# A change to a kernel

A Trainium2 kernel in Tile. Each change is traced through the code before it is run; then its result is given, and at the end why.

## The inputs

From the reference program:

~~~python
kernel_name = 'mk_perceiver_d4_seqx_r4_96a312'
~~~

The reference program's inputs, by name, type and shape:

~~~text
x: float32 [8, 64, 256]
ctx_512: float32 [8, 1601, 128]
L0_xattn_ln1_g: float32 [256]
L0_xattn_ln1_b: float32 [256]
L0_xattn_ln2_g: float32 [256]
L0_xattn_ln2_b: float32 [256]
L0_xattn_a1_wq: float32 [16, 256, 32]
L0_xattn_a1_wk: float32 [16, 256, 32]
L0_xattn_a1_wv: float32 [16, 256, 32]
L0_xattn_a1_li1_w: float32 [512, 256]
L0_xattn_a1_li1_b: float32 [256]
L0_xattn_a1_lnx_g: float32 [256]
L0_xattn_a1_lnx_b: float32 [256]
L0_xattn_a1_lny_g: float32 [256]
L0_xattn_a1_lny_b: float32 [256]
L0_xattn_a1_ln3_g: float32 [256]
L0_xattn_a1_ln3_b: float32 [256]
L0_xattn_a1_li2_w: float32 [256, 1024]
L0_xattn_a1_li2_b: float32 [1024]
L0_xattn_a1_li3_w: float32 [1024, 256]
L0_xattn_a1_li3_b: float32 [256]
L0_xattn_a2_wq: float32 [16, 256, 32]
L0_xattn_a2_wk: float32 [16, 128, 32]
L0_xattn_a2_wv: float32 [16, 128, 32]
L0_xattn_a2_li1_w: float32 [512, 256]
L0_xattn_a2_li1_b: float32 [256]
L0_xattn_a2_lnx_g: float32 [256]
L0_xattn_a2_lnx_b: float32 [256]
L0_xattn_a2_lny_g: float32 [128]
L0_xattn_a2_lny_b: float32 [128]
L0_xattn_a2_ln3_g: float32 [256]
L0_xattn_a2_ln3_b: float32 [256]
L0_xattn_a2_li2_w: float32 [256, 1024]
L0_xattn_a2_li2_b: float32 [1024]
L0_xattn_a2_li3_w: float32 [1024, 256]
L0_xattn_a2_li3_b: float32 [256]
L0_attn_Wqkv: float32 [256, 768]
L0_attn_bqkv: float32 [768]
L0_attn_Wo: float32 [256, 256]
L0_attn_bo: float32 [256]
L0_attn_gamma: float32 [256]
L0_attn_beta: float32 [256]
L0_ffn_Wg: float32 [256, 8]
L0_ffn_W1: float32 [8, 256, 352]
L0_ffn_W2: float32 [8, 256, 352]
L0_ffn_W3: float32 [8, 352, 256]
L0_ffn_Ws1: float32 [256, 704]
L0_ffn_Ws2: float32 [256, 704]
L0_ffn_Ws3: float32 [704, 256]
L1_xattn_Wq: float32 [256, 256]
L1_xattn_bq: float32 [256]
L1_xattn_Wk: float32 [128, 256]
L1_xattn_bk: float32 [256]
L1_xattn_Wv: float32 [128, 256]
L1_xattn_bv: float32 [256]
L1_attn_time_decay: float32 [256]
L1_attn_time_first: float32 [256]
L1_attn_time_mix_k: float32 [256]
L1_attn_time_mix_v: float32 [256]
L1_attn_time_mix_r: float32 [256]
L1_attn_Wk: float32 [256, 256]
L1_attn_Wv: float32 [256, 256]
L1_attn_Wr: float32 [256, 256]
L1_attn_Wo: float32 [256, 256]
L1_ffn_w_router: float32 [256, 8]
L1_ffn_w1: float32 [8, 256, 1024]
L1_ffn_w2: float32 [8, 1024, 256]
L1_ffn_bias: float32 [1, 1, 256]
L2_xattn_Wq: float32 [256, 1024]
L2_xattn_Wk: float32 [128, 1024]
L2_xattn_Wv: float32 [128, 1024]
L2_xattn_Wo: float32 [1024, 256]
L2_xattn_bo: float32 [256]
L2_attn_Wq: float32 [256, 256]
L2_attn_Wk: float32 [256, 256]
L2_attn_Wv: float32 [256, 256]
L2_attn_Wu: float32 [256, 256]
L2_attn_bu: float32 [256]
L2_ffn_gate_w: float32 [8, 256]
L2_ffn_w1: float32 [8, 256, 256]
L2_ffn_b1: float32 [8, 256]
L2_ffn_w2: float32 [8, 256, 256]
L2_ffn_b2: float32 [8, 256]
L2_ffn_w3: float32 [8, 256, 256]
L2_ffn_b3: float32 [8, 256]
L2_ffn_sw1: float32 [256, 256]
L2_ffn_sb1: float32 [256]
L2_ffn_sw2: float32 [256, 256]
L2_ffn_sb2: float32 [256]
L2_ffn_sw3: float32 [256, 256]
L2_ffn_sb3: float32 [256]
L3_xattn_Wq: float32 [256, 256]
L3_xattn_Wkv: float32 [512, 128]
L3_xattn_Wo: float32 [256, 256]
L3_attn_Wq: float32 [256, 256]
L3_attn_bq: float32 [256]
L3_attn_Wk: float32 [256, 256]
L3_attn_bk: float32 [256]
L3_attn_Wv: float32 [256, 256]
L3_attn_bv: float32 [256]
L3_attn_Wd: float32 [256, 256]
L3_attn_bd: float32 [256]
L3_ffn_gate_w: float32 [16, 256]
L3_ffn_w_gate_up: float32 [16, 256, 256]
L3_ffn_w_down: float32 [16, 128, 256]
L3_ffn_shared_w_gate: float32 [704, 256]
L3_ffn_shared_w_up: float32 [704, 256]
L3_ffn_shared_w_down: float32 [256, 704]
L3_ffn_shared_gate_w: float32 [1, 256]
~~~

## The kernel

This version passes the check below. Parts that the changes do not touch are left out, as marked.

~~~python
from contextlib import ExitStack
import numpy as np
import concourse.bacc as bacc
import concourse.bass as bass
import concourse.tile as tile
from concourse import mybir
from concourse._compat import with_exitstack
from concourse.bass_utils import run_bass_kernel_spmd
F32 = mybir.dt.float32
AF = mybir.ActivationFunctionType
ALU = mybir.AluOpType
AX = mybir.AxisListType
PSUM = bass.MemoryType.PSUM
P = 128
B, S, C = 8, 64, 256
NT = B * S
NI = NT // P
H = 16
M, CY = 1601, 128
KT = (M + P - 1) // P
# ... lines 21 to 24 left out
def _rows(w):
    k, n = w.shape
    kc = -(-k // P)
    if kc * P != k:
        w = np.concatenate([w, np.zeros((kc * P - k, n), w.dtype)], 0)
    return np.ascontiguousarray(w.reshape(kc, P, n).transpose(1, 0, 2)).reshape(P, kc * n)
def _heads(w):
    return np.ascontiguousarray(w.transpose(1, 0, 2)).reshape(w.shape[1], -1)
# ... lines 33 to 41 left out
def _v_slots(w, d):
    order = [h for pair in _slot_heads(d) for h in pair]
    return np.ascontiguousarray(w.reshape(*w.shape[:-1], H, d)[..., order, :]).reshape(w.shape)
def _o_slots(w, d):
    pairs = _slot_heads(d)
    per = P // d
    order = [pairs[sh * per + s][hh] for sh in range(len(pairs) // per) for hh in range(2) for s in range(per)]
    return np.ascontiguousarray(w.reshape(H, d, -1)[order]).reshape(w.shape)
def _wk_slots(w, d):
    hpc = P // d
    out = np.zeros((P, H, CY), w.dtype)
    for h in range(H):
        r = (h % hpc) * d
        out[r : r + d, h, :] = w[:, h * d : (h + 1) * d].T
    return out.reshape(P, H * CY)
def _wv_slots(w, d):
    hpc = P // d
    out = np.zeros((CY, H, P), w.dtype)
    for h in range(H):
        r = (h % hpc) * d
        out[:, h, r : r + d] = w[:, h * d : (h + 1) * d]
# ... lines 63 to 68 stand in the diff
    p = np.arange(P)
    parts = {}
    parts["ident"] = np.eye(P)
# ... lines 72 to 77 stand in the diff
    pos = np.arange(S, dtype=np.float32)
    sign = np.where(p % 2 == 0, -1.0, 1.0)[:, None]
    inv = (np.float32(1.0) / np.float32(10000.0) ** (np.arange(0, 16, 2, dtype=np.float32) / np.float32(16))).astype(np.float32)
    ang = (pos[:, None] * inv[None, :]).astype(np.float32).astype(np.float64)
    a0 = ang[:, (p % 16) // 2].T
    a0 = np.concatenate([a0] * 4, 1)
    parts["r0c"], parts["r0s"] = np.cos(a0), np.sin(a0) * sign
    th = (np.float32(1.0) / np.float32(10000.0) ** (np.arange(P, dtype=np.float32) / np.float32(P))).astype(np.float32)
    ang = (pos[:, None] * th[None, :]).astype(np.float32).astype(np.float64)
    a2 = [ang[:, (c * P + p) // 2].T for c in (0, 0, 1, 1)]
    parts["r2c"] = np.concatenate([np.cos(a) for a in a2], 1)
    parts["r2s"] = np.concatenate([np.sin(a) * sign for a in a2], 1)
    at, n = {}, 0
    for k, v in parts.items():
        at[k] = (n, v.shape[1])
        n += v.shape[1]
    return np.ascontiguousarray(np.concatenate([np.asarray(v, np.float32) for v in parts.values()], 1)), at
def _layout(z):
    a = {}
    a["x"] = np.ascontiguousarray(z["x"].reshape(NI, P, C).transpose(1, 0, 2)).reshape(P, NI * C)
    ctx = z["ctx_512"]
    pad = np.concatenate([ctx, np.zeros((B, KT * P - M, CY), ctx.dtype)], 1)
    pad = np.concatenate([pad, np.ones((B, KT * P, 1), ctx.dtype)], 2)
    a["cn"] = np.ascontiguousarray(pad.reshape(B, KT, P, CY + 1).transpose(0, 2, 1, 3)).reshape(B, P, KT * (CY + 1))
    a["ct"] = np.ascontiguousarray(ctx.transpose(0, 2, 1))
    f = "L0_xattn_"
    for s, short in ((f + "a1_", "a1"), (f + "a2_", "a2")):
        a[short + "wq"] = _rows(_heads(z[s + "wq"]))
        if short == "a1":
            a["a1wk"] = _rows(_heads(z[s + "wk"]))
            a["a1wv"] = _rows(_v_slots(_heads(z[s + "wv"]), 32))
        else:
            a["a2wk"] = _wk_slots(_heads(z[s + "wk"]), 32)
            a["a2wv"] = _wv_slots(_heads(z[s + "wv"]), 32)
        a[short + "li1"] = _rows(_o_slots(z[s + "li1_w"], 32) if short == "a1" else z[s + "li1_w"])
        a[short + "li2"] = _rows(z[s + "li2_w"])
        a[short + "li3"] = _rows(z[s + "li3_w"])
    w = z["L0_attn_Wqkv"]
    wq, wk, wv = w[:, :C], w[:, C : 2 * C], w[:, 2 * C :]
    a["b0q"] = np.concatenate([_rows(wq), _rows(_swap(wq))], 1)
    a["b0k"] = np.concatenate([_rows(wk), _rows(_swap(wk))], 1)
    a["b0vo"] = np.concatenate([_rows(_v_slots(wv, 16)), _rows(_o_slots(z["L0_attn_Wo"], 16))], 1)
    f = "L0_ffn_"
    a["f0g"] = _rows(z[f + "Wg"])
    a["f0up"] = np.stack([np.concatenate([_rows(u), _rows(v)], 1) for u, v in zip(z[f + "W1"], z[f + "W2"])])
    a["f0dn"] = np.stack([_rows(u) for u in z[f + "W3"]])
    a["f0s1"], a["f0s2"], a["f0s3"] = _rows(z[f + "Ws1"]), _rows(z[f + "Ws2"]), _rows(z[f + "Ws3"])
    f = "L1_xattn_"
    a["x1q"] = _rows(z[f + "Wq"])
    a["x1kv"] = np.concatenate([_rows(np.ascontiguousarray(z[f + "Wk"].T)), z[f + "Wv"]], 1)
    f = "L1_attn_"
    t = {k: _rows(np.ascontiguousarray(z[f + k].T)) for k in ("Wk", "Wv", "Wr", "Wo")}
    a["r1a"] = np.concatenate([t["Wk"], t["Wv"]], 1)
    a["r1b"] = np.concatenate([t["Wr"], t["Wo"]], 1)
    a["f1g"] = _rows(z["L1_ffn_w_router"])
    a["f1up"] = np.stack([_rows(u) for u in z["L1_ffn_w1"]])
    a["f1dn"] = np.stack([_rows(u) for u in z["L1_ffn_w2"]])
    f = "L2_xattn_"
    a["x2q"] = _rows(z[f + "Wq"])
    a["x2k"] = _wk_slots(z[f + "Wk"], 64)
    a["x2v"] = _wv_slots(z[f + "Wv"], 64)
    a["x2o"] = _rows(z[f + "Wo"])
    f = "L2_attn_"
    wq, wk = (np.ascontiguousarray(z[f + k].T) for k in ("Wq", "Wk"))
    wv, wu = (np.ascontiguousarray(z[f + k].T) for k in ("Wv", "Wu"))
    a["b2q"] = np.concatenate([_rows(wq), _rows(_swap(wq))], 1)
    a["b2k"] = np.concatenate([_rows(wk), _rows(_swap(wk))], 1)
    a["b2vo"] = np.concatenate([_rows(_v_slots(wv, 16)), _rows(_o_slots(wu, 16))], 1)
    f = "L2_ffn_"
    a["f2g"] = _rows(np.ascontiguousarray(z[f + "gate_w"].T))
    a["f2w"] = np.stack([
        np.concatenate([_rows(u), _rows(v), _rows(d)], 1)
        for u, v, d in zip(z[f + "w1"], z[f + "w3"], z[f + "w2"])
    ])
    a["f2s"] = np.concatenate([_rows(z[f + k]) for k in ("sw1", "sw3", "sw2")], 1)
# ... lines 153 to 161 stand in the diff
    a["b3vo"] = np.concatenate([_rows(_v_slots(z[f + "Wv"], 16)), _rows(_o_slots(z[f + "Wd"], 16))], 1)
    f = "L3_ffn_"
    gates = np.concatenate([z[f + "gate_w"], z[f + "shared_gate_w"]], 0)
    a["f3g"] = _rows(np.ascontiguousarray(gates.T))
    a["f3w"] = np.stack([
        np.concatenate([_rows(u), _rows(d)], 1) for u, d in zip(z[f + "w_gate_up"], z[f + "w_down"])
    ])
    for k, s in (("f3s1", "shared_w_gate"), ("f3s2", "shared_w_up"), ("f3s3", "shared_w_down")):
        a[k] = _rows(np.ascontiguousarray(z[f + s].T))
    cols = {}
    for s in ("a1", "a2"):
        for k in ("lnx_g", "lnx_b", "lny_g", "lny_b", "ln3_g", "ln3_b", "li2_b"):
            cols[f"{s}{k}"] = z[f"L0_xattn_{s}_{k}"]
    bq = z["L0_attn_bqkv"]
    cols["b0q"], cols["b0k"] = bq[:C], bq[C : 2 * C]
    cols["b0qs"], cols["b0ks"] = _swap(bq[:C]), _swap(bq[C : 2 * C])
    cols["x1bq"], cols["x1bk"] = z["L1_xattn_bq"], z["L1_xattn_bk"]
    for k in ("time_decay", "time_first", "time_mix_k", "time_mix_v", "time_mix_r"):
        cols[k] = z["L1_attn_" + k]
    cols["f2b1"], cols["f2b3"] = z["L2_ffn_b1"].reshape(-1), z["L2_ffn_b3"].reshape(-1)
# ... lines 182 to 184 left out
    at, n, parts = {}, 0, []
    for k, v in cols.items():
        c = _pcol(v)
        at[k] = (n, c.shape[1])
        n += c.shape[1]
        parts.append(c)
    a["cols"] = np.ascontiguousarray(np.concatenate(parts, 1))
    rows = {
# ... lines 193 to 196 left out
        "f1b": "L1_ffn_bias", "x2o": "L2_xattn_bo", "b2u": "L2_attn_bu", "f2sb2": "L2_ffn_sb2", "b3d": "L3_attn_bd",
    }
    rows = {k: z[v].reshape(C) for k, v in rows.items()}
    rows["b0v"], rows["b3v"] = _v_slots(bq[2 * C :], 16), _v_slots(z["L3_attn_bv"], 16)
    a["rows"] = np.ascontiguousarray(np.stack(list(rows.values())))
    a["const"], cat = _constants()
    return a, at, {k: i for i, k in enumerate(rows)}, cat
@with_exitstack
def perceiver(ctx: ExitStack, tc: tile.TileContext, d, col_at, row_at, const_at, out):
    nc = tc.nc
    keep = ctx.enter_context(tc.tile_pool(name="keep", bufs=1))
    wpool = ctx.enter_context(tc.tile_pool(name="w", bufs=6))
    rpool = ctx.enter_context(tc.tile_pool(name="r", bufs=4))
    nat = ctx.enter_context(tc.tile_pool(name="nat", bufs=3))
    small = ctx.enter_context(tc.tile_pool(name="small", bufs=4))
    tpool = ctx.enter_context(tc.tile_pool(name="t", bufs=2))
    X = keep.tile([P, NI, C], F32, tag="X", name="X")
    nc.sync.dma_start(X.rearrange("p i c -> p (i c)"), d["x"])
    const = keep.tile([P, d["const"].shape[1]], F32, tag="const", name="const")
    nc.sync.dma_start(const, d["const"])
    cols = keep.tile([P, d["cols"].shape[1]], F32, tag="cols", name="cols")
# ... lines 218 to 222 left out
    def K(name):
        n, w = const_at[name]
        return const[:, n : n + w]
    def col(name, c=0):
        n, _ = col_at[name]
        return cols[:, n + c : n + c + 1]
    ident = K("ident")
    def weight(name, e=None):
        src = d[name] if e is None else d[name][e]
        n = src.shape[1]
        assert n <= WSLOT, (name, n)
        t = wpool.tile([P, WSLOT], F32, tag="w", name=f"w_{name}_{e}")
        nc.sync.dma_start(t[:, :n], src)
        return t[:, :n]
    def chunks(w, n):
        return w.rearrange("p (k n) -> p k n", n=n)
# ... lines 239 to 244 left out
    def evac(dst, src):
        turn[0] ^= 1
        if turn[0]:
            nc.scalar.copy(dst, src)
        else:
            nc.vector.tensor_copy(dst, src)
# ... lines 251 to 258 left out
    def normed(src, name="xn"):
        dst = nat.tile([P, NI, C], F32, tag="nat", name=name)
        for i in range(NI):
            normed_tile(dst[:, i, :], src[:, i, :])
        return dst
    def bc_rows(r):
        return r.unsqueeze(1).to_broadcast([P, NI, C])
    def transposed(ps, src, *affines):
        pairs = affines or (None,)
        dsts = [tpool.tile([P, C // P, NT], F32, tag="T", name="T") for _ in pairs]
        for c in range(C // P):
            t = ps.tile([P, 512], F32, tag="ps", name="pst")
            for i in range(NI):
                nc.tensor.transpose(t[:, i * P : (i + 1) * P], src[:, i, c * P : (c + 1) * P], ident)
            for dst, pair in zip(dsts, pairs):
                if pair is None:
                    evac(dst[:, c, :], t)
                else:
                    nc.vector.tensor_scalar(dst[:, c, :], t, col(pair[0], c), col(pair[1], c), ALU.mult, ALU.add)
        return dsts if affines else dsts[0]
    def lin_T(ps, w, src, n, done, size=None):
        kc = src.shape[1]
        for c in range(-(-n // P)):
            m = min(P, n - c * P)
            t = ps.tile([P, 512], F32, tag="ps", name="psl")
            for k in range(kc):
                nc.tensor.matmul(t[:m, :NT], w[:, k, c * P : c * P + m], src[:, k, :], start=k == 0, stop=k == kc - 1)
            done(c, t[:m, :NT])
    def lin_nat(ps, w, srcT, done):
        kc, n = w.shape[1], w.shape[2]
        for i in range(NI):
            t = ps.tile([P, 512], F32, tag="ps", name="psn")
            for k in range(kc):
                nc.tensor.matmul(t[:, :n], srcT[:, k, i * P : (i + 1) * P], w[:, k, :], start=k == 0, stop=k == kc - 1)
            done(i, t[:, :n])
# ... lines 294 to 305 left out
    def self_pools(key):
        return (
            tc.tile_pool(name="ps", bufs=4, space=PSUM), tc.tile_pool(name="psS", bufs=1, space=PSUM),
            tc.tile_pool(name="psO", bufs=1, space=PSUM), tc.tile_pool(name=key, bufs=2),
        )
    def turned_tile(ps, pool, src, *affines):
        t = ps.tile([P, 512], F32, tag="ps", name="pst")
# ... lines 313 to 315 left out
        for n, pair in enumerate(affines or (None,)):
            dst = pool.tile([P, C // P, P], F32, tag=f"xT{n}", name="xT")
# ... lines 318 to 329 left out
    def self_attention(ps, psS, psO, pool, begin, project, wv, wo, dim, done, bv=None, future=False):
# ... lines 331 to 334 left out
        hm = nhp * 2
# ... lines 336 to 345 left out
        def values(i):
            src = st[i]["src"]
            pv = ps.tile([P, 512], F32, tag="ps", name="psv")
            for k in range(src.shape[1]):
                nc.tensor.matmul(pv[:, : H * dim], src[:, k, :], wv[:, k, :], start=k == 0, stop=k == src.shape[1] - 1)
            for b in range(2):
                half = slice(b * S, (b + 1) * S)
                v3 = lambda x: x[half, : H * dim].rearrange("p (j x) -> p j x", x=2 * dim)
                dst = vzs[i % 3][half, :, b, : 2 * dim]
# ... lines 355 to 361 left out
        def score(i):
            qz, kT = st[i]["qz"], st[i]["kT"]
            x = psS.tile([P, 1024], F32, tag="S", name="psS")
            for c in range(nch):
                for hp in range(nhp):
                    for b in range(2):
                        tok = slice(b * S, (b + 1) * S)
                        for g in range(2):
                            rows = slice(g * 64, g * 64 + 64)
                            at = g * 512 + (c * nhp + hp) * P + b * S
                            pair = qz[rows, 2 * c + b, 2 * hp : 2 * hp + 2, :].rearrange("p h s -> p (h s)")
                            nc.tensor.matmul(x[:, at : at + S], pair, kT[rows, c, tok], start=True, stop=True)
            x3 = x.rearrange("p (j s) -> p j s", s=S)
# ... lines 375 to 377 left out
            pr = pool.tile([P, 16, S], F32, tag="pr", name="pr")
# ... lines 379 to 395 left out
            pT = pool.tile([P, 8, P], F32, tag="pT", name="pT")
            for g, eng in ((0, nc.scalar.copy), (1, nc.vector.tensor_copy)):
                t = ps.tile([P, 512], F32, tag="ps", name="psp")
# ... lines 399 to 426 left out
            t = ps.tile([P, 512], F32, tag="ps", name="pso")
# ... lines 428 to 432 left out
            oT = pool.tile([P, nsh * 2, P], F32, tag="oT", name="oT")
# ... lines 434 to 438 left out
        def leave(i):
            oT = st[i]["oT"]
            t = ps.tile([P, 512], F32, tag="ps", name="psn")
            n = nsh * 2
            for k in range(n):
                nc.tensor.matmul(t[:, :C], oT[:, k, :], wo[:, k, :], start=k == 0, stop=k == n - 1)
            done(i, t[:, :C])
            st[i].clear()
        wavefront(begin, enter, score, turn, answer, turn_out, leave)
    def rope_qk(ps, pool, xT, wq, wk, rope, shift=None):
        a = ps.tile([P, 512], F32, tag="ps", name="psq")
        u = ps.tile([P, 512], F32, tag="ps", name="psw")
# ... lines 451 to 464 left out
    def spread(pool, q, hm, nch):
        n = hm.shape[1]
        qz = pool.tile([P, nch * 2, n, S], F32, tag="qz", name="qz")
# ... lines 468 to 475 left out
    HALF = ((0, 7), (7, KT))
    FLASH = {mybir.EngineType.PE, mybir.EngineType.Activation, mybir.EngineType.DVE}
# ... lines 478 to 481 left out
    def load_T(pool, b):
        t = pool.tile([P, M], F32, tag="ct", name="ct")
        nc.sync.dma_start(t, d["ct"][b])
        return t
    def keys(kt):
        return min(P, M - kt * P)
    def flash(ps, psS, psO, pool, tiles):
        units = [(t, n) for t in range(len(tiles)) for n in range(2)]
        st = [dict() for _ in tiles]
        un = [dict() for _ in units]
        later = []
        def scores(u):
            t, n = units[u]
            tl, s = tiles[t], st[t]
            if n == 0:
                s["nm"] = small.tile([P, 4], F32, tag="nm", name="nm", bufs=6)
            nm = s["nm"]
            lo, hi = HALF[n][0] * P, min(M, HALF[n][1] * P)
            x = psS.tile([P, 1024], F32, tag="S", name="psS")
            for at in range(lo, hi, 512):
                to = min(at + 512, hi)
                tl["scores"](at, to, x[:, at - lo : to - lo])
            nc.vector.tensor_reduce(nm[:, n : n + 1], x[:, : hi - lo], AX.X, ALU.max, negate=True)
            if tl.get("shift") is not None:
                nc.vector.tensor_scalar(nm[:, n : n + 1], nm[:, n : n + 1], tl["shift"], tl["shift"], ALU.subtract, ALU.add)
            if n == 1:
                nc.vector.tensor_tensor(nm[:, 2:3], nm[:, 0:1], nm[:, 1:2], ALU.min)
            un[u]["x"] = x
        def weigh(u):
            t, n = units[u]
            nm = st[t]["nm"]
            lo, hi = HALF[n][0] * P, min(M, HALF[n][1] * P)
            pr = pool.tile([P, 7 * P], F32, tag="P", name="P", bufs=3)
            nc.scalar.activation(pr[:, : hi - lo], un[u]["x"][:, : hi - lo], AF.Exp, bias=nm[:, 2 * n : 2 * n + 1])
            if n == 1:
                nc.scalar.activation(nm[:, 3:4], nm[:, 0:1], AF.Exp, bias=nm[:, 2:3], scale=-1.0)
            un[u]["pr"] = pr
        def turned(u):
            t, n = units[u]
            k0, k1 = HALF[n]
            pr = un[u]["pr"]
            pT = pool.tile([P, 7, P], F32, tag="pT", name="pT", bufs=3)
            for g, eng in ((k0, nc.scalar.copy), (k0 + 4, nc.vector.tensor_copy)):
                kts = list(range(g, min(g + 4, k1)))
                x = ps.tile([P, 512], F32, tag="ps", name="psp")
                for j, kt in enumerate(kts):
                    nc.tensor.transpose(x[: keys(kt), j * P : (j + 1) * P], pr[:, (kt - k0) * P : (kt - k0) * P + keys(kt)], ident)
                whole = [kt for kt in kts if keys(kt) == P]
                m = len(whole)
                eng(pT[:, g - k0 : g - k0 + m, :], x[:, : m * P].rearrange("p (j x) -> p j x", x=P))
                if m < len(kts):
                    eng(pT[: keys(kts[-1]), g - k0 + m, :], x[: keys(kts[-1]), m * P : (m + 1) * P])
            un[u]["pT"] = pT
        def summed(u):
            t, n = units[u]
            tl, s = tiles[t], st[t]
            if n == 0:
                s["oa"] = psO.tile([P, 512], F32, tag="oa", name="psav")
            oa = s["oa"]
            tl["av"](oa[:, n * CO : (n + 1) * CO], un[u]["pT"], range(*HALF[n]))
            un[u].clear()
            if n == 0:
                s["u0"] = pool.tile([P, CO], F32, tag="u0", name="u0")
                return
            u0 = s["u0"]
            nc.scalar.activation(u0, oa[:, :CO], AF.Copy, scale=s["nm"][:, 3:4])
            u1 = pool.tile([P, CO + 1], F32, tag="u1", name="u1")
            nc.vector.tensor_tensor(u1[:, :CO], oa[:, CO : 2 * CO], u0, ALU.add)
            nc.vector.reciprocal(u1[:, CO : CO + 1], u1[:, CY : CY + 1])
            more = tl["done"](u1[:, :CY], u1[:, CO : CO + 1])
            if more:
                later.append(more)
        n = len(units)
        with tc.manual_schedule(engines=FLASH):
# ... lines 556 to 558 left out
                    for f in tiles[units[i + 2][0]].get("before", {}).get(units[i + 2][1], ()):
# ... lines 560 to 573 left out
    def flash_pools(key):
        return (
            tc.tile_pool(name="ps", bufs=2, space=PSUM), tc.tile_pool(name="psS", bufs=2, space=PSUM),
            tc.tile_pool(name="psO", bufs=2, space=PSUM), tc.tile_pool(name=key + "f", bufs=2),
        )
    def cross_attention(ps, psS, psO, pool, qT, wk, wv, dim, scale, outT, ln=None):
# ... lines 580 to 583 left out
        cns, cts, qks, oTs, os = {}, {}, {}, {}, {}
        def fetch(b):
            cns[b] = load_nat(pool, b)
            if not ln:
                cts[b] = load_T(pool, b)
# ... lines 589 to 604 left out
        def turn_context(b, g):
            if g == 0:
                cts[b] = pool.tile([P, M], F32, tag="ct", name="ct")
            kts = list(range(g, min(g + 4, KT)))
            t = ps.tile([P, 512], F32, tag="ps", name="psc")
# ... lines 610 to 613 left out
        def ask(b, g):
            if g == 0:
                qks[b] = pool.tile([P, H * S], F32, tag="qk", name="qk")
            t = ps.tile([P, 512], F32, tag="ps", name="psqk")
            for j in range(8):
                h = 8 * g + j
                nc.tensor.matmul(t[:, j * S : (j + 1) * S], wk3[:, h, :], qT[:, h // hpc, b * S : (b + 1) * S], start=True, stop=True)
            nc.scalar.activation(qks[b][:, g * 512 : (g + 1) * 512], t, AF.Copy, scale=scale)
        def answer(b):
            t = ps.tile([P, 512], F32, tag="ps", name="pso")
            for c in range(nch):
                for hh in range(hpc):
                    h = c * hpc + hh
                    nc.tensor.matmul(
                        t[:, c * S : (c + 1) * S], wv3[:, h, :], oTs[b][:, h * S : (h + 1) * S], start=hh == 0, stop=hh == hpc - 1
                    )
            nc.vector.tensor_copy(outT[:, :, b * S : (b + 1) * S], t[:, : nch * S].rearrange("p (c s) -> p c s", s=S))
        def turn_out(b, g):
            if g == 0:
                oTs[b] = pool.tile([P, H * S], F32, tag="oT", name="oT")
            t = ps.tile([P, 512], F32, tag="ps", name="psot")
            for j in range(4):
                nc.tensor.transpose(t[:, j * P : (j + 1) * P], os[b, g][:, j, :], ident)
            dst = oTs[b][:, g * 512 : (g + 1) * 512]
            if ln:
                nc.scalar.activation(dst, t, AF.Identity, bias=col(ln[1]), scale=col(ln[0]))
            else:
                nc.scalar.copy(dst, t)
        def tile_of(b, j):
            g = j // 4
            def scores(lo, hi, t):
                nc.tensor.matmul(t, qks[b][:, j * P : (j + 1) * P], cts[b][:, lo:hi], start=True, stop=True)
            def av(t, pT, kts):
                for kt in kts:
                    n = keys(kt)
                    nc.tensor.matmul(t, pT[:n, kt - kts[0], :], cns[b][:n, kt, :], start=kt == kts[0], stop=kt == kts[-1])
# ... lines 650 to 658 left out
            before = {0: [], 1: []}
            if b + 1 < B:
                at = {(0, 1): [lambda: fetch(b + 1)], (6, 0): [lambda: ask(b + 1, 0)], (6, 1): [lambda: ask(b + 1, 1)]}
                if ln:
                    at[1, 1] = [lambda: center(b + 1)]
                    at[2, 1] = [lambda: square(b + 1)]
                    for g4 in range(4):
                        at[4 + g4 // 2, g4 % 2] = [lambda g4=g4: turn_context(b + 1, 4 * g4)]
                for n in range(2):
                    before[n] = at.get((j, n), [])
            return dict(scores=scores, av=av, done=done, before=before)
        fetch(0)
        if ln:
            center(0)
            square(0)
            for g4 in range(4):
                turn_context(0, 4 * g4)
# ... lines 676 to 681 stand in the diff
        for i in range(NI):
            for k in range(C // P):
                nc.tensor.matmul(t[:, i * n : (i + 1) * n], srcT[:, k, i * P : (i + 1) * P], w[:, k, :], start=k == 0, stop=k == C // P - 1)
        lg = pool.tile([P, NI, n], F32, tag="lg", name="lg")
        nc.vector.tensor_copy(lg, t[:, : NI * n].rearrange("p (i n) -> p i n", n=n))
        return lg
    def wide_e(x, e):
        return x.unsqueeze(2).to_broadcast([P, NI, e])
    def softmax_e(pool, lg, e):
        sc = pool.tile([P, NI, e], F32, tag="sc", name="sc")
        m = pool.tile([P, NI], F32, tag="gm", name="gm")
        nc.vector.tensor_reduce(m, lg, AX.X, ALU.max)
        nc.vector.tensor_tensor(sc, lg, wide_e(m, e), ALU.subtract)
        nc.scalar.activation(sc, sc, AF.Exp)
        s = pool.tile([P, NI], F32, tag="gs", name="gs")
        nc.vector.tensor_reduce(s, sc, AX.X, ALU.add)
        r = pool.tile([P, NI], F32, tag="gr", name="gr")
        nc.vector.reciprocal(r, s)
        nc.vector.tensor_tensor(sc, sc, wide_e(r, e), ALU.mult)
        return sc
    def top2(pool, sc, e):
        ei = K("eiota")[:, :e].unsqueeze(1).to_broadcast([P, NI, e])
        hots, vals = [], []
        left = sc
        for n in range(2):
            m = pool.tile([P, NI], F32, tag=f"m{n}", name=f"m{n}")
            nc.vector.tensor_reduce(m, left, AX.X, ALU.max)
# ... lines 709 to 712 left out
            nc.vector.tensor_reduce(ix, eq, AX.X, ALU.min)
# ... lines 714 to 717 left out
            if n == 0:
                left = pool.tile([P, NI, e], F32, tag="left", name="left")
                nc.vector.scalar_tensor_tensor(left, hot, -3.0e38, sc, ALU.mult, ALU.add)
        return hots, vals
    def gated(ps, pool, srcT, wg, wu, wd, n, done, bg=None, bu=None):
        nh = -(-n // P)
        hT = pool.tile([P, nh, NT], F32, tag=f"hT{nh}", name="hT")
        kc = C // P
        for c in range(nh):
            m = min(P, n - c * P)
            tg = ps.tile([P, 512], F32, tag="ps", name="psg")
            tu = ps.tile([P, 512], F32, tag="ps", name="psu")
# ... lines 730 to 732 left out
            sg = pool.tile([P, NT], F32, tag="sg", name="sg")
# ... lines 734 to 736 left out
            else:
                nc.scalar.activation(sg[:m], tg[:m], AF.Silu, bias=bg(c))
                nc.vector.scalar_tensor_tensor(hT[:m, c, :], tu[:m], bu(c), sg[:m], ALU.add, ALU.mult)
        for i in range(NI):
            t = ps.tile([P, 512], F32, tag="ps", name="psd")
# ... lines 742 to 745 left out
    def into_X(i, t):
# ... lines 747 to 751 left out
    def add_row_to_X(name):
        nc.vector.tensor_tensor(X, X, bc_rows(row(name)), ALU.add)
    def general(n=8):
        return tc.tile_pool(name="ps", bufs=n, space=PSUM)
# ... lines 756 to 763 left out
    with tc.tile_pool(name="l0res", bufs=1) as res:
# ... lines 765 to 767 left out
        wq, wk, wv = (chunks(weight("a1" + k), 512) for k in ("wq", "wk", "wv"))
        li1 = chunks(weight("a1li1"), C)
        g1, b1, r1 = row("ln1_g"), row("ln1_b"), row("a1li1_b")
        ps, psS, psO, pool = self_pools("a1")
        with ps as ps, psS as psS, psO as psO, pool as pool:
# ... lines 773 to 782 left out
            def project(i):
                xT, yT = turned_tile(ps, pool, xns[i], ("a1lnx_g", "a1lnx_b"), ("a1lny_g", "a1lny_b"))
                q = ps.tile([P, 512], F32, tag="ps", name="psq")
                proj_tile(q, wq, xT, 4)
                k = ps.tile([P, 512], F32, tag="ps", name="psk")
                proj_tile(k, wk, yT, 4)
                qz = spread(pool, q.rearrange("p (c s) -> p c s", s=P), K("hm32"), 4)
                kT = pool.tile([P, 4, P], F32, tag="kT", name="kT")
# ... lines 791 to 795 left out
        with general() as ps, tc.tile_pool(name="m1", bufs=1) as mp:
# ... lines 797 to 801 left out
        with tc.tile_pool(name="a2o", bufs=1) as op:
            oT = op.tile([P, 4, NT], F32, tag="oT", name="oT2")
            with tc.tile_pool(name="a2", bufs=1) as pool:
                wq, wk, wv, li1 = (weight("a2" + k) for k in ("wq", "wk", "wv", "li1"))
                qT = pool.tile([P, 4, NT], F32, tag="qT", name="qT")
# ... lines 807 to 809 left out
                ps, psS, psO, fp = flash_pools("a2")
                with ps as ps, psS as psS, psO as psO, fp as fp:
                    cross_attention(ps, psS, psO, fp, qT, wk, wv, 32, 32 ** -0.5, oT, ln=("a2lny_g", "a2lny_b"))
            with general() as ps, tc.tile_pool(name="m2", bufs=1) as mp:
# ... lines 814 to 818 left out
    def small_attention(key, wq, wk, wvo, begin, xn, done, rope=None, bq=None, bk=None, bv=None):
        ps, psS, psO, pool = self_pools(key)
        with ps as ps, psS as psS, psO as psO, pool as pool:
# ... lines 822 to 824 left out
            for n, b in enumerate((bq, bk) if bq else ()):
                for c in range(2):
                    dst = shift[:, 2 * n + c, :]
# ... lines 828 to 838 left out
                    t = ps.tile([P, 512], F32, tag="ps", name="psq")
# ... lines 840 to 845 left out
    wq, wk, wvo = (chunks(weight(k), C) for k in ("b0q", "b0k", "b0vo"))
# ... lines 847 to 871 left out
    with general() as ps, tc.tile_pool(name="f0", bufs=2) as pool:
        wg = chunks(weight("f0g"), 8)
        xT = transposed(ps, normed(X))
# ... lines 875 to 879 left out
        r = pool.tile([P, NI], F32, tag="pr", name="pr")
# ... lines 881 to 891 left out
    with tc.tile_pool(name="x1", bufs=1) as pool:
        wq = chunks(weight("x1q"), C)
        wkv = weight("x1kv")
        wk, wv = chunks(wkv[:, : 2 * CY], CY), wkv[:, 2 * CY :]
        qT = pool.tile([P, 2, NT], F32, tag="qT", name="qT")
        qk = pool.tile([P, NT], F32, tag="qk", name="qk")
        qb = pool.tile([P, NI], F32, tag="qb", name="qb")
        oT = pool.tile([P, NT], F32, tag="oT", name="oT")
        with general() as ps:
            xT = transposed(ps, normed(X))
            lin_T(ps, wq, xT, C, lambda c, t: nc.scalar.activation(qT[:, c, :], t, AF.Identity, bias=col("x1bq", c)))
            lin_T(ps, wk, qT, CY, lambda c, t: evac(qk, t))
            t = ps.tile([P, 512], F32, tag="ps", name="psb")
# ... lines 905 to 908 left out
        ps, psS, psO, fp = flash_pools("x1")
        with ps as ps, psS as psS, psO as psO, fp as fp:
            ctx_of = {}
            def fetch(i):
                for j in range(2):
                    cn = fp.tile([P, KT, CO], F32, tag="cn", name="cn", bufs=4)
                    nc.sync.dma_start(cn.rearrange("p k c -> p (k c)"), d["cn"][2 * i + j])
                    ct = fp.tile([P, M], F32, tag="ct", name="ct", bufs=4)
                    nc.sync.dma_start(ct, d["ct"][2 * i + j])
                    ctx_of[2 * i + j] = cn, ct
            def tile_of(i):
                def scores(lo, hi, t):
                    for j in range(2):
                        at = (2 * i + j) * S
                        nc.tensor.matmul(t[j * S : (j + 1) * S], qk[:, at : at + S], ctx_of[2 * i + j][1][:, lo:hi], start=True, stop=True)
# ... lines 924 to 935 left out
                        t = ps.tile([P, 512], F32, tag="ps", name="psot")
# ... lines 937 to 945 left out
    with general() as ps, tc.tile_pool(name="r1", bufs=1) as pool:
        NC_ = C // P
        wkv, wro = chunks(weight("r1a"), C), chunks(weight("r1b"), C)
        xT = transposed(ps, normed(X))
# ... lines 950 to 958 left out
        for n, (k, w, dst) in enumerate((("k", wkv[:, 0:2], kk), ("v", wkv[:, 2:4], vv), ("r", wro[:, 0:2], rr))):
# ... lines 960 to 971 left out
        n0, _ = col_at["time_decay"]
# ... lines 973 to 982 left out
        for j in range(6):
            s = 1 << j
            old, new = pp[j % 2], pp[1 - j % 2]
            lo, hi = (lambda x: g3(x)[:, :, : S - s]), (lambda x: g3(x)[:, :, s:])
# ... lines 987 to 1001 left out
        lo, hi = (lambda x: g3(x)[:, :, : S - 1]), (lambda x: g3(x)[:, :, 1:])
# ... lines 1003 to 1020 left out
    with general() as ps, tc.tile_pool(name="f1", bufs=2) as pool:
# ... lines 1022 to 1024 left out
        xT = transposed(ps, xn)
        sc = softmax_e(pool, logits(ps, pool, wg, xT), 8)
        hots, _ = top2(pool, sc, 8)
        sel = pool.tile([P, NI, 8], F32, tag="sel", name="sel")
# ... lines 1029 to 1031 left out
        t = ps.tile([P, 512], F32, tag="ps", name="pspos")
        for i in range(NI):
            for j in range(i + 1):
                nc.tensor.matmul(t[:, i * 8 : (i + 1) * 8], K("tri") if j == i else ones, sel[:, j, :], start=j == 0, stop=j == i)
        pos = pool.tile([P, NI, 8], F32, tag="pos", name="pos")
        nc.vector.scalar_tensor_tensor(pos, t[:, : NI * 8].rearrange("p (i e) -> p i e", e=8), 1.0, sel, ALU.add, ALU.mult)
        nc.vector.tensor_scalar(pos, pos, -1.0, None, ALU.add)
        put = pool.tile([P, NI, 8, CAP], F32, tag="put", name="put", bufs=1)
        get = pool.tile([P, NI, 8, P], F32, tag="get", name="get", bufs=1)
        for i in range(NI):
            for g in range(2):
                t = ps.tile([P, 512], F32, tag="ps", name="psget")
                for j in range(4):
                    e = 4 * g + j
                    nc.vector.tensor_scalar(put[:, i, e, :], K("iota"), pos[:, i, e : e + 1], None, ALU.is_equal)
                    dw = pool.tile([P, CAP], F32, tag="dw", name="dw", bufs=4)
                    nc.gpsimd.tensor_scalar(dw, put[:, i, e, :], w[:, i, e : e + 1], 1.0, ALU.mult, ALU.mult)
                    nc.tensor.transpose(t[:, j * P : (j + 1) * P], dw, ident)
                evac(get[:, i, 4 * g : 4 * g + 4, :], t.rearrange("p (j x) -> p j x", x=P))
        xb = pool.tile([P, C // P, 8, CAP], F32, tag="xb", name="xb", bufs=1)
        for c in range(C // P):
            for g in range(2):
                t = ps.tile([P, 512], F32, tag="ps", name="psxb")
# ... lines 1055 to 1059 left out
                evac(xb[:, c, 4 * g : 4 * g + 4, :], t.rearrange("p (e s) -> p e s", s=CAP))
        ye = pool.tile([P, 8, C], F32, tag="ye", name="ye", bufs=1)
        for e in range(8):
            up, dn = chunks(weight("f1up", e), 1024), chunks(weight("f1dn", e), C)
            hT = pool.tile([P, 8, CAP], F32, tag="hT", name="hT")
            for g in range(2):
                t = ps.tile([P, 512], F32, tag="ps", name="psh")
# ... lines 1067 to 1071 left out
            t = ps.tile([P, 512], F32, tag="ps", name="psy")
            for f in range(8):
                nc.tensor.matmul(t[:, :C], hT[:, f, :], dn[:, f, :], start=f == 0, stop=f == 7)
            evac(ye[:, e, :], t[:, :C])
        add_row_to_X("f1b")
        for i in range(NI):
            t = ps.tile([P, 512], F32, tag="ps", name="psc")
            for e in range(8):
                nc.tensor.matmul(t[:, :C], get[:, i, e, :], ye[:, e, :], start=e == 0, stop=e == 7)
            into_X(i, t[:, :C])
    def plain_cross(key, dim, scale):
        nch = H * dim // P
        with tc.tile_pool(name=key, bufs=1) as pool:
            wq, wk, wv, wo = (weight(key + k) for k in "qkvo")
            qT = pool.tile([P, nch, NT], F32, tag="qT", name="qT")
            oT = pool.tile([P, nch, NT], F32, tag="oTall", name="oTall")
            with general() as ps:
                xT = transposed(ps, normed(X))
                lin_T(ps, chunks(wq, H * dim), xT, H * dim, lambda c, t: evac(qT[:, c, :], t))
            ps, psS, psO, fp = flash_pools(key)
# ... lines 1092 to 1099 stand in the diff
    attend_into_X("b2", (wq[:, 0:2], wq[:, 2:4]), (wk[:, 0:2], wk[:, 2:4]), wvo, "b2u", rope=(K("r2c"), K("r2s")))
    with general() as ps, tc.tile_pool(name="f2", bufs=2) as pool:
        wg = chunks(weight("f2g"), 8)
        b2 = pool.tile([8, C], F32, tag="b2", name="b2", bufs=1)
        nc.sync.dma_start(b2, d["f2b"])
        xT = transposed(ps, normed(X))
        sc = softmax_e(pool, logits(ps, pool, wg, xT), 8)
        hots, _ = top2(pool, sc, 8)
        w = pool.tile([P, NI, 8], F32, tag="wt", name="wt")
        nc.vector.tensor_tensor(w, hots[0], hots[1], ALU.add)
        nc.vector.tensor_tensor(w, w, sc, ALU.mult)
        t = ps.tile([P, 512], F32, tag="ps", name="pswt")
        for i in range(NI):
            nc.tensor.transpose(t[:8, i * P : (i + 1) * P], w[:, i, :], ident)
        wT = pool.tile([8, NT], F32, tag="wT", name="wT", bufs=1)
        nc.vector.tensor_copy(wT, t[:8])
        add_row_to_X("f2sb2")
        for i in range(NI):
            t = ps.tile([P, 512], F32, tag="ps", name="psb2")
            nc.tensor.matmul(t[:, :C], wT[:, i * P : (i + 1) * P], b2, start=True, stop=True)
            into_X(i, t[:, :C])
        for e in range(-1, 8):
            ww = chunks(weight("f2s") if e < 0 else weight("f2w", e), C)
            b1, b3, n = ("f2sb1", "f2sb3", 0) if e < 0 else ("f2b1", "f2b3", 2 * e)
            gated(
                ps, pool, xT, ww[:, 0:2], ww[:, 2:4], ww[:, 4:6], C,
# ... lines 1126 to 1132 stand in the diff
        wg = chunks(weight("f3g"), 17)
        xT = transposed(ps, normed(X))
        lg = logits(ps, pool, wg, xT)
        gate = pool.tile([P, NI], F32, tag="gate", name="gate")
        nc.scalar.activation(gate, lg[:, :, 16], AF.Sigmoid)
        sc = softmax_e(pool, lg[:, :, :16], 16)
        hots, (m1, m2) = top2(pool, sc, 16)
        r = pool.tile([P, NI], F32, tag="pr", name="pr")
        nc.vector.tensor_tensor(r, m1, m2, ALU.add)
        nc.vector.reciprocal(r, r)
        w = pool.tile([P, NI, 16], F32, tag="wt", name="wt")
        nc.vector.tensor_tensor(w, hots[0], hots[1], ALU.add)
        nc.vector.tensor_tensor(w, w, sc, ALU.mult)
        nc.vector.tensor_tensor(w, w, wide_e(r, 16), ALU.mult)
        gated(
            ps, pool, xT, chunks(weight("f3s1"), 704), chunks(weight("f3s2"), 704), chunks(weight("f3s3"), C), 704,
            into_X_by(lambda i: gate[:, i : i + 1]),
        )
        for e in range(16):
            ww = weight("f3w", e)
            gu = chunks(ww[:, : 2 * C], C)
            gated(
                ps, pool, xT, gu[:, :, :P], gu[:, :, P:], chunks(ww[:, 2 * C :], C), P,
                into_X_by(lambda i: w[:, i, e : e + 1]),
            )
    for i in range(NI):
        nc.sync.dma_start(out[i * P : (i + 1) * P, :], X[:, i, :])
def kernel(**inputs):
# ... lines 1161 to 1163 left out
    for name, a in arrays.items():
        a = np.ascontiguousarray(a)
        named[f"in_{name}_dram"] = a
        aps[name] = nc.dram_tensor(f"in_{name}_dram", a.shape, mybir.dt.from_np(a.dtype), kind="ExternalInput").ap()
    out = nc.dram_tensor("out_0_dram", (NT, C), F32, kind="ExternalOutput").ap()
# ... lines 1169 to 1171 left out
    return r.results[0]["out_0_dram"].reshape(B, S, C)
~~~

## The check

Each version is built for the chip and then run in the instruction-level simulator with its race detector on. The run must end, and the outputs must be finite and agree with the reference within bounds. A version can fail by a data race, a semaphore race, a deadlock, NaN or inf, wrong values, a read of memory that it has not written, or a refusal by the build. The simulator fills memory that was never written with NaN and refuses most reads of bytes that still belong to an earlier tile. Tile gives a tile its slot at its first write; tiles of one tag take their slots in the order in which the code first writes them, while other ready work may be reordered; a deadlock over slots is found when the kernel is built.

## Change 1, to the kernel above

~~~diff
--- before.py
+++ after.py
@@ -63,6 +63,8 @@
     return out.reshape(CY, H * P)
 def _swap(w):
     return np.ascontiguousarray(w.reshape(*w.shape[:-1], -1, 2)[..., ::-1]).reshape(w.shape)
+def _halves_swapped(w):
+    return np.ascontiguousarray(w.reshape(*w.shape[:-1], -1, 2, P // 2)[..., ::-1, :]).reshape(w.shape)
 def _pcol(v):
     return np.ascontiguousarray(v.reshape(-1, P).T)
 def _constants():
@@ -72,6 +74,11 @@
     parts["tri"] = (p[:, None] < p[None, :]).astype(np.float64)
     parts["hm16"] = (p[:, None] % 64 // 16 == np.arange(4)[None, :]) * 0.25
     parts["hm32"] = (p[:, None] % 64 // 32 == np.arange(2)[None, :]) * 32 ** -0.5
+    sel = np.zeros((P, 2, P))
+    for n in range(2):
+        sel[4 * n + p // 32, n, p] = 1.0
+    parts["sel32"] = sel.reshape(P, 2 * P)
+    parts["own16"] = (p[:, None] // 16 % 2 == p[None, :] // S).astype(np.float64)
     parts["future"] = (np.arange(S)[None, :] > (p % S)[:, None]).astype(np.float64)
     parts["iota"] = np.broadcast_to(p.astype(np.float64), (P, P))
     parts["eiota"] = np.broadcast_to(np.arange(16) - BIG, (P, 16))
@@ -153,9 +160,9 @@
     a["f2b"] = z[f + "b2"]
     f = "L3_xattn_"
     wkv = np.ascontiguousarray(z[f + "Wkv"].T)
-    a["x3q"] = _rows(np.ascontiguousarray(z[f + "Wq"].T))
-    a["x3k"] = _wk_slots(wkv[:, :C], 16)
-    a["x3v"] = _wv_slots(wkv[:, C:], 16)
+    wq = np.ascontiguousarray(z[f + "Wq"].T)
+    a["x3q"] = _rows(np.concatenate([wq, _halves_swapped(wq)], 1))
+    a["x3kv"] = np.concatenate([wkv[:, :C], _halves_swapped(wkv[:, :C]), wkv[:, C:]], 1)
     a["x3o"] = _rows(np.ascontiguousarray(z[f + "Wo"].T))
     f = "L3_attn_"
     a["b3qk"] = np.concatenate([_rows(z[f + "Wq"]), _rows(z[f + "Wk"])], 1)
@@ -676,6 +683,168 @@
         ask(0, 0)
         ask(0, 1)
         flash(ps, psS, psO, pool, [tile_of(b, j) for b in range(B) for j in range(NTL)])
+    CUT = ((0, 448, 896), (896, 1249, M))
+    def narrow_attention(ps, psS, psO, pool, q, wkv, outT):
+        hm = K("hm16")
+        cts, qzs, kTs, vs, quads = {}, {}, {}, {}, {}
+        units = [(b, c, n, j) for b in range(B) for c in range(2) for n in range(2) for j in range(4)]
+        un = [dict() for _ in units]
+        flip = [0]
+        def out_of(dst, src):
+            flip[0] ^= 1
+            (nc.scalar.copy if flip[0] else nc.vector.tensor_copy)(dst, src)
+        def fetch(b):
+            if b < B:
+                cts[b] = load_T(pool, b)
+        def ask(b):
+            qzs[b] = qz = pool.tile([P, 4, 4, S], F32, tag="qz", name="qz")
+            for m in range(4):
+                nc.gpsimd.tensor_scalar(qz[:, :, m, :], q[:, :, b * S : (b + 1) * S], hm[:, m : m + 1], None, ALU.mult)
+        def key_part(b, c, n, h):
+            if (n, h) == (0, 0):
+                kTs[b, c] = pool.tile([P, M], F32, tag="kT", name="kT", bufs=3)
+            lo, hi = CUT[n][h : h + 2]
+            t = ps.tile([P, 512], F32, tag="ps", name="psk")
+            nc.tensor.matmul(t[:, : hi - lo], wkv[:, h * C + c * P : h * C + (c + 1) * P], cts[b][:, lo:hi], start=True, stop=True)
+            out_of(kTs[b, c][:, lo:hi], t[:, : hi - lo])
+        def value_part(b, k):
+            if k == 0:
+                vs[b] = pool.tile([P, KT, C], F32, tag="v", name="v")
+            t = ps.tile([P, 512], F32, tag="ps", name="psv")
+            kts = range(k, min(k + 2, KT))
+            for kt in kts:
+                at = (kt - k) * C
+                n = keys(kt)
+                nc.tensor.matmul(t[:n, at : at + C], cts[b][:, kt * P : kt * P + n], wkv[:, 2 * C : 3 * C], start=True, stop=True)
+            n = keys(kts[-1])
+            m = len(kts)
+            out_of(vs[b][:n, k : k + m, :], t[:n, : m * C].rearrange("p (k c) -> p k c", c=C))
+        prep = [lambda b, c=c, n=n, h=h: key_part(b, c, n, h) for c in range(2) for n in range(2) for h in range(2)]
+        prep += [lambda b, k=k: value_part(b, k) for k in range(0, KT, 2)]
+        def scores(u):
+            b, c, n, j = units[u]
+            if n == 0 and j == 0:
+                quads[b, c] = dict(
+                    nm=small.tile([P, 3, 4], F32, tag="nm3", name="nm3"), sums=small.tile([P, 2, 4], F32, tag="sums", name="sums")
+                )
+            nm = quads[b, c]["nm"]
+            x = psS.tile([P, 2, 512], F32, tag="S", name="psS")
+            w = CUT[n][1] - CUT[n][0]
+            if n == 1:
+                nc.vector.memset(x[:, 1, w - 1 : w], -3.0e38)
+            for h in range(2):
+                lo, hi = CUT[n][h : h + 2]
+                rows = slice(64 * ((j // 2) ^ h), 64 * ((j // 2) ^ h) + 64)
+                pair = qzs[b][rows, 2 * h + c, 2 * (j % 2) : 2 * (j % 2) + 2, :].rearrange("p h s -> p (h s)")
+                nc.tensor.matmul(x[:, h, : hi - lo], pair, kTs[b, c][rows, lo:hi], start=True, stop=True)
+            nc.vector.tensor_reduce(nm[:, n, j : j + 1], x[:, :, :w], AX.XY, ALU.max, negate=True)
+            if n == 1:
+                nc.vector.tensor_tensor(nm[:, 2, j : j + 1], nm[:, 0, j : j + 1], nm[:, 1, j : j + 1], ALU.min)
+            un[u]["x"] = x
+        def weigh(u):
+            b, c, n, j = units[u]
+            qd = quads[b, c]
+            w = CUT[n][1] - CUT[n][0]
+            pr = pool.tile([P, 7 * P], F32, tag="P", name="P", bufs=3)
+            nc.scalar.activation(
+                pr[:, : 2 * w].rearrange("p (h x) -> p h x", h=2), un[u]["x"][:, :, :w], AF.Exp,
+                bias=qd["nm"][:, 2 * n, j : j + 1], accum_out=qd["sums"][:, n, j : j + 1],
+            )
+            un[u]["pr"] = pr
+        def turned(u):
+            b, c, n, j = units[u]
+            k0, k1 = HALF[n]
+            pr = un[u]["pr"]
+            if j == 0:
+                quads[b, c]["pT"] = pool.tile([P, 4, 7, P], F32, tag="pT4", name="pT4")
+            pT = quads[b, c]["pT"]
+            for g, eng in ((k0, nc.scalar.copy), (k0 + 4, nc.vector.tensor_copy)):
+                kts = list(range(g, min(g + 4, k1)))
+                x = ps.tile([P, 512], F32, tag="ps", name="psp")
+                for i, kt in enumerate(kts):
+                    nc.tensor.transpose(x[: keys(kt), i * P : (i + 1) * P], pr[:, (kt - k0) * P : (kt - k0) * P + keys(kt)], ident)
+                whole = [kt for kt in kts if keys(kt) == P]
+                m = len(whole)
+                eng(pT[:, j, g - k0 : g - k0 + m, :], x[:, : m * P].rearrange("p (j x) -> p j x", x=P))
+                if m < len(kts):
+                    eng(pT[: keys(kts[-1]), j, g - k0 + m, :], x[: keys(kts[-1]), m * P : (m + 1) * P])
+            un[u].clear()
+        def summed(u):
+            b, c, n, j = units[u]
+            if j < 3:
+                return []
+            qd = quads[b, c]
+            if n == 0:
+                qd["oa"] = psO.tile([P, 512], F32, tag="oa", name="psav")
+            oa, pT = qd["oa"], qd["pT"]
+            kts = range(*HALF[n])
+            for kt in kts:
+                m = keys(kt)
+                for g in range(4):
+                    nc.tensor.matmul(
+                        oa[32 * g : 32 * g + 32, n * P : (n + 1) * P], vs[b][:m, kt, c * P + 32 * g : c * P + 32 * g + 32],
+                        pT[:m, g, kt - kts[0], :], start=kt == kts[0], stop=kt == kts[-1],
+                    )
+            if n == 0:
+                return []
+            nm, sums = qd["nm"], qd["sums"]
+            w = small.tile([P, 12], F32, tag="w12", name="w12")
+            def weights():
+                nc.gpsimd.tensor_tensor(w[:, 8:12], nm[:, 2, :], nm[:, 0, :], ALU.subtract)
+                nc.scalar.activation(w[:, 8:12], w[:, 8:12], AF.Exp)
+                nc.gpsimd.tensor_tensor(w[:, 0:4], sums[:, 0, :], w[:, 8:12], ALU.mult)
+                nc.gpsimd.tensor_tensor(w[:, 0:4], w[:, 0:4], sums[:, 1, :], ALU.add)
+            def shares():
+                nc.vector.reciprocal(w[:, 4:8], w[:, 0:4])
+                nc.gpsimd.tensor_tensor(w[:, 0:4], w[:, 4:8], w[:, 8:12], ALU.mult)
+            def across():
+                t = ps.tile([P, 512], F32, tag="ps", name="psw")
+                nc.tensor.transpose(t[:8, :P], w[:, 0:8], ident)
+                wT = pool.tile([8, P], F32, tag="wT", name="wT")
+                nc.scalar.copy(wT, t[:8, :P])
+                qd["wT"] = wT
+            def over_channels():
+                t = ps.tile([P, 512], F32, tag="ps", name="pswb")
+                for i in range(2):
+                    nc.tensor.matmul(t[:, i * P : (i + 1) * P], K("sel32")[:8, i * P : (i + 1) * P], qd["wT"], start=True, stop=True)
+                wb = pool.tile([P, 2 * P], F32, tag="wb", name="wb")
+                nc.scalar.copy(wb, t[:, : 2 * P])
+                qd["wb"] = wb
+            def leave():
+                r = pool.tile([P, 2 * P], F32, tag="res", name="res")
+                nc.vector.tensor_tensor(r, oa[:, : 2 * P], qd["wb"], ALU.mult)
+                nc.gpsimd.tensor_tensor(r[:, :P], r[:, :P], r[:, P:], ALU.add)
+                nc.gpsimd.tensor_tensor(r[:, :P], r[:, :P], K("own16"), ALU.mult)
+                nc.gpsimd.tensor_tensor(outT[:, c, b * S : (b + 1) * S], r[:, :S], r[:, S:P], ALU.add)
+            return [weights, shares, across, over_channels, leave]
+        fetch(0)
+        fetch(1)
+        ask(0)
+        n = len(units)
+        later = {}
+        with tc.manual_schedule(engines=FLASH):
+            for f in prep:
+                f(0)
+            for i in range(-2, n + 6):
+                if 0 <= i + 2 < n:
+                    scores(i + 2)
+                if 0 <= i < n:
+                    turned(i)
+                if 0 <= i + 2 < n:
+                    weigh(i + 2)
+                if 0 <= i < n:
+                    b, k = i // 16, i % 16
+                    if k == 0:
+                        fetch(b + 2)
+                        if b + 1 < B:
+                            ask(b + 1)
+                    elif b + 1 < B:
+                        prep[k - 1](b + 1)
+                if 0 <= i - 1 < n:
+                    for at, f in enumerate(summed(i - 1)):
+                        later[i + 1 + at] = f
+                if i in later:
+                    later.pop(i)()
     def logits(ps, pool, w, srcT):
         n = w.shape[2]
         t = ps.tile([P, 512], F32, tag="ps", name="psg")
@@ -1092,8 +1261,7 @@
             with ps as ps, psS as psS, psO as psO, fp as fp:
                 cross_attention(ps, psS, psO, fp, qT, wk, wv, dim, scale, oT)
             with general() as ps:
-                if key == "x2":
-                    add_row_to_X("x2o")
+                add_row_to_X(key + "o")
                 lin_nat(ps, chunks(wo, C), oT, into_X)
     plain_cross("x2", 64, 64 ** -0.5)
     wq, wk, wvo = (chunks(weight(k), C) for k in ("b2q", "b2k", "b2vo"))
@@ -1126,7 +1294,18 @@
                 into_X if e < 0 else into_X_by(lambda i: w[:, i, e : e + 1]),
                 bg=lambda c: col(b1, n + c), bu=lambda c: col(b3, n + c),
             )
-    plain_cross("x3", 16, 0.25)
+    with tc.tile_pool(name="x3", bufs=1) as pool:
+        wq, wkv, wo = (weight("x3" + k) for k in ("q", "kv", "o"))
+        qT = pool.tile([P, 4, NT], F32, tag="qT", name="qT")
+        oT = pool.tile([P, 2, NT], F32, tag="oTall", name="oTall")
+        with general() as ps:
+            xT = transposed(ps, normed(X))
+            lin_T(ps, chunks(wq, 2 * C), xT, 2 * C, lambda c, t: evac(qT[:, c, :], t))
+        ps, psS, psO, fp = flash_pools("x3")
+        with ps as ps, psS as psS, psO as psO, fp as fp:
+            narrow_attention(ps, psS, psO, fp, qT, wkv, oT)
+        with general() as ps:
+            lin_nat(ps, chunks(wo, C), oT, into_X)
     wqk, wvo = chunks(weight("b3qk"), C), chunks(weight("b3vo"), C)
     attend_into_X("b3", wqk[:, 0:2], wqk[:, 2:4], wvo, "b3d", bq="b3bq", bk="b3bk", bv="b3v")
     with general() as ps, tc.tile_pool(name="f3", bufs=2) as pool:
~~~

### Trace

1. Hunks in order.
- `_halves_swapped` is a new host helper.
- The constants gain `sel32` (256 columns) and `own16` (128 columns).
- `x3q` becomes [128, 1024], and `x3kv` [128, 768] replaces `x3k` and `x3v`.
- `narrow_attention` is new. Its tags are `ct` (through `load_T`), `qz`, `kT` (3 buffers), `v`, `P` (3), `pT4`, `wT`, `wb`, `res`, and in `small` `nm3`, `sums`, `w12`. In PSUM it uses `S`, `ps` and `oa`.
- `plain_cross` always adds `key + "o"`.
- The x3 call becomes an explicit block with `qT` [P,4,NT] and `oTall` [P,2,NT].

2. Host layout. `reshape(..., -1, 2, 64)[..., ::-1, :]` exchanges the 64-column halves of every 128-chunk. `lin_T` with n = 512 makes four chunks: 0 and 1 plain, 2 and 3 swapped. `qz` index `2 * h + c` picks the same variant as `wkv[:, h * C + c * P ...]`. For j = 2, h = 1 the rows are 64*((1)^1) = 0..63, which in the swapped chunk hold channels 64..127. The masks 2*(j%2) and +1 select heads 4 and 5, channels 64..95, which is pair 2. The mapping agrees, and `hm16` carries the 0.25 scale. `wkv` has CY = 128 rows, so it needs no `_rows`. Removing the x2 test is harmless because `plain_cross` is now called only for x2.

3. Widths. CUT gives 448+448 and 353+352. For n = 1, does the flattened `pr` stay contiguous in keys? Positions 0..352 are keys 896..1248 and 353..704 are 1249..1600, with 705 the padding. Column 352 of half 1 is set by `nc.vector.memset(x[:, 1, w - 1 : w], -3.0e38)`, and the matmul writes 0..351. The exponential of the pad is 0. `turned` reads up to (12-7)*128+65 = 705 positions, so the pad is never transposed. The start flag clears bits only, not the memset data, as the Trainium skill's PSUM page states.

4. PSUM: `ps` takes 2 banks, `S` 2 slots of 2 banks, `oa` 2, which is 8 in all. Outputs at `oa[32 * g : 32 * g + 32]` start at partitions 0/32/64/96, the column-tile positions that the skill's TensorE page allows. The four groups interleaved over kt lie in different quadrants, and the PSUM page treats those as independent. The n = 1 group in the same bank starts only after n = 0 is complete, at disjoint columns, so cleared bits do not hurt. VectorE takes one PSUM input in `leave`; GpSimd touches SBUF only.

5. Slots over the batches. At i = 16b+5, `prep[4]` takes a fourth `kT`. It needs the slot of (b,0), whose last reader is scores(16b+7), issued at the top of that same iteration. `kT(b+1,0)` at k = 1 takes the slot of (b-1,1), last read at i = 16b-3. `ct(b+2)` at k = 0 replaces `ct(b)`, last read by `prep[14]` at 16b-1. `v(b+1)` at k = 9 replaces v(b-1), last read at i = 16b. `P` with three buffers: weigh(i+2) reuses the slot of unit i-1, already turned. No cycle shows.

6. Weights. `w[:, 8:12]` = exp(m0 - m), the total is s0*w8 + s1, columns 4..7 are the reciprocal and 0..3 that times w8. After the transpose, rows 0..3 serve n = 0 and rows 4..7 serve n = 1. `sel[4 * n + p // 32, n, p]` spreads row 4n+g onto channels 32g..32g+31, and `own16` picks the head's own query half. `later` gets five entries every 8 units, i+1..i+5, without collision, and `range(-2, n + 6)` reaches the last.

7. `pT4` runs through a dictionary entry keyed by (b, c), not by n: `if j == 0: quads[b, c]["pT"] = pool.tile([P, 4, 7, P] ...)`. Units go j innermost, then n, so unit 3 is (0,0,0,3) and unit 4 is (0,0,1,0), with the same key. Does `summed` of unit 3 see its own tile? By hand:
- i = 0: `turned(0)` makes tile A and writes A[:,0].
- i = 1, 2, 3: A[:,1], A[:,2], A[:,3]. At i = 3 `summed(2)` has j = 2 and returns at `if j < 3`.
- i = 4: `scores(6)`, then `turned(4)`: n = 1, j = 0, so `quads[0,0]["pT"]` becomes tile B, and only B[:,0] is written (k-tiles 0..5 of that half, the last on 65 partitions). Then `weigh(6)`, `prep[3](1)`, then `summed(3)`.
- `summed(3)` evaluates `oa, pT = qd["oa"], qd["pT"]`, and gets B.

8. Could something save A? `pT` is looked up at call time inside `summed`, and `turned(i)` stands before `summed(i - 1)` in the loop body. Nothing stores the old tile under another name. So for n = 0, kts = 0..6, the matmuls read `pT[:m, g, kt - kts[0], :]` from B with m = 128. For kt = 0, g = 0 this is the wrong half's weights. For g = 1, B[:,1] is first written by `turned(5)`, an iteration later, and g = 2, 3 later still. Index 6 of B[:,0] is never written either, since n = 1 has only six k-tiles. Tile traces in program order, so those reads precede the writes and gain no dependency on them.

9. The middle trip is the same: unit 11 at i = 12 follows `turned(12)`, (0,1,1,0), same key (0,1). For n = 1, unit 7 at i = 8 follows `turned(8)` of (0,1,0,0), another key, so B is still seen. Thus every n = 0 half, on every schedule, reads a tile whose slices 1..3 have no write yet. The first case is in B's first use: the second `pT4` slot, fresh in this pool, holds either never written memory or an earlier pool's bytes.

10. Space, since the pool is large, in bytes.
- Attention pool: ct 12864, qz 8192, kT 19296, v 26624, P 10752, pT4 28672, wT/wb/res 5120: 111520.
- The x3 pool is 12288.
- Outside: X 4096, const 7520, w 49152 if WSLOT is 2048, r 4096, nat 12288, t 8192, cols and small near 2.7 KiB.
- The sum is about 212 thousand against roughly 212992. WSLOT and some keep tiles are left out, so a refusal for space is possible but not shown by the printed lines.

11. Weighing. Layout, masks, softmax merging and slot rotation close. Certain on every schedule is the `quads[b, c]["pT"]` overwrite: `summed(3)` at i = 4 reads slices of the new `pT4` tile that nothing has written. The simulator should stop at that read, or see NaN from it. That read of unwritten or foreign bytes comes before any output comparison. The space margin is the lesser risk.

Verdict before the run: it reads memory that it has not written, or goes out of bounds (chance of passing: 3 in 100).

### Result

The version read memory that it had not written, or went out of bounds.

~~~text
RuntimeError: Attempt to read data for sbuf tensor pT4_13593 (id: 1681) accessed memory that's uninitialized
~~~

## Trying a fix

Steps 7 to 9 of the trace found this fault. The message's tensor, pT4_13593, is a tile of the tag pT4, and "uninitialized" fits slices 1 to 3, still unwritten when summed(3) reads them at i = 4. A repair must let each half n keep its own tile.

~~~diff
--- before.py
+++ after.py
@@ -757,6 +757,6 @@
             pr = un[u]["pr"]
             if j == 0:
-                quads[b, c]["pT"] = pool.tile([P, 4, 7, P], F32, tag="pT4", name="pT4")
-            pT = quads[b, c]["pT"]
+                quads[b, c]["pT", n] = pool.tile([P, 4, 7, P], F32, tag="pT4", name="pT4")
+            pT = quads[b, c]["pT", n]
             for g, eng in ((k0, nc.scalar.copy), (k0 + 4, nc.vector.tensor_copy)):
                 kts = list(range(g, min(g + 4, k1)))
@@ -777,5 +777,5 @@
             if n == 0:
                 qd["oa"] = psO.tile([P, 512], F32, tag="oa", name="psav")
-            oa, pT = qd["oa"], qd["pT"]
+            oa, pT = qd["oa"], qd["pT", n]
             kts = range(*HALF[n])
             for kt in kts:
~~~

With n in the key, summed(3) reads the tile that turned(0) to turned(3) filled. Two pT4 slots suffice: turned(8) reuses the first slot after summed(3) was issued at i = 4, and turned(12) the second after summed(7) at i = 8. No tile is added, so space is unchanged. The remaining risk is a later fault the stop hid, such as wrong values in the merging; masks, halves and sums recount correctly. Chance of passing: 90 in 100.

The patched version passed the check.

The run confirms the cause and that the two `pT4` slots suffice, with values within bounds; the patched version was not run on a chip. The patch cures the fault: each half reads its own tile. It gives up nothing of the change and no overlap, and adds no tile. Placing `summed(i - 1)` ahead of `turned(i)` in the loop would be another place to mend, not tested here.

## Why change 1 failed

The rule comes from the code: a name looked up at call time yields its last binding. Before the change, `flash` stored the tile as `un[u]["pT"]`, one entry per unit, so no later unit could rebind it.

A chip would be harmed, by the code alone: every n = 0 sum would multiply values of k-tiles 0 to 6 by the other half's weights or stale bytes (not run).

The trace in hindsight. The forecast was right. Step 7 decided it by running i = 0 to 4 by hand, and step 8 closed the escape by noting that `pT` is looked up inside `summed`. Step 9's recurrence at unit 11, and unit 7 escaping because `turned(8)` has another key, recount correctly. Step 10 left the space sum open on left-out lines, `WSLOT` among them; the patched version keeps the same tags, shapes and buffer counts, so its build settles that they fit. Its pass also bears out steps 2 to 6 within the simulator: layout, padding, banks, slot rotation and merging.

To carry over. When a software-pipelined loop runs one stage of unit i before a later stage of unit i - 1, check that every dictionary entry shared between them still names the tile of unit i - 1 when the later stage looks it up. A key that holds each index at which the tile is replaced ensures this, and so does running the later stage's lookup before the rebinding. Run the loop by hand across the first boundary at which the tile is replaced.
